# A change to a kernel

A Trainium2 kernel in Tile. Each change is traced through the code before it is run; then its result is given, and at the end why.

## The inputs

From the reference program:

~~~python
kernel_name = 'mk_sandwich_d2_jaxref_r8_b8f403'
~~~

The reference program's inputs, by name, type and shape:

~~~text
L0_attn_x: float32 [4, 1024, 128]
L0_attn_W_in: float32 [512, 128]
L0_attn_conv_w: float32 [256, 1, 3]
L0_attn_conv_b: float32 [256]
L0_attn_W_xproj: float32 [40, 256]
L0_attn_W_dt: float32 [256, 8]
L0_attn_b_dt: float32 [256]
L0_attn_A_log: float32 [256, 16]
L0_attn_D: float32 [256]
L0_attn_W_out: float32 [128, 256]
L0_ffn_gate_w: float32 [8, 128]
L0_ffn_W1: float32 [8, 128, 512]
L0_ffn_b1: float32 [8, 512]
L0_ffn_W2: float32 [8, 512, 128]
L0_ffn_b2: float32 [8, 128]
L0_ffn_sW1: float32 [128, 512]
L0_ffn_sb1: float32 [512]
L0_ffn_sW2: float32 [512, 128]
L0_ffn_sb2: float32 [128]
L1_attn_Wq: float32 [128, 512]
L1_attn_Wkv: float32 [128, 1024]
L1_attn_Wout: float32 [512, 128]
L1_attn_lambda_q1: float32 [32]
L1_attn_lambda_k1: float32 [32]
L1_attn_lambda_q2: float32 [32]
L1_attn_lambda_k2: float32 [32]
L1_attn_gamma: float32 [64]
L1_ffn_ln1_w: float32 [128]
L1_ffn_ln1_b: float32 [128]
L1_ffn_ln2_w: float32 [128]
L1_ffn_ln2_b: float32 [128]
L1_ffn_smha_sim: float32 [128, 8]
L1_ffn_smha_gates: float32 [8]
L1_ffn_q_proj: float32 [8, 128, 128]
L1_ffn_k_proj: float32 [8, 128, 128]
L1_ffn_v_proj: float32 [8, 128, 128]
L1_ffn_o_proj: float32 [8, 128, 128]
L1_ffn_moe_sim: float32 [128, 8]
L1_ffn_moe_gates: float32 [8]
L1_ffn_w1: float32 [8, 128, 128]
L1_ffn_w2: float32 [8, 128, 128]
~~~

## The kernel

This version passes the check below.

~~~python
import math
from contextlib import ExitStack
import concourse.bass as bass
import concourse.tile as tile
from concourse import mybir
from concourse._compat import with_exitstack
from concourse.masks import make_causal_mask, make_identity
F32 = mybir.dt.float32
AF = mybir.ActivationFunctionType
ALU = mybir.AluOpType
AX = mybir.AxisListType
PSUM = bass.MemoryType.PSUM
DRAM = bass.MemoryType.DRAM
P = 128
B, T, C = 4, 1024, 128
NB = T // P
HALF = 512
LN_EPS = 1e-5
NS, DTR, DE = 16, 8, 256
NPROJ = DTR + 2 * NS
E, FF = 8, 512
NK = FF // P
H, HD = 8, 32
LAMBDA_INIT = 0.8 - 0.6 * math.exp(-0.3 * 1)
RMS_EPS = 1e-8
V_CW, V_CB, V_BDT, V_D, V_A = 0, 3, 4, 5, 6
NV = V_A + NS
def bc(ap, shape):
    return ap.unsqueeze(len(shape) - 1).to_broadcast(shape)
@with_exitstack
def model_kernel(ctx: ExitStack, tc: tile.TileContext, a: dict, out: bass.AP, phases: int = 4):
    nc = tc.nc
    const = ctx.enter_context(tc.tile_pool(name="const", bufs=1))
    small = ctx.enter_context(tc.tile_pool(name="small", bufs=3))
    x_d = a["x"].rearrange("b (n p) c -> b p n c", p=P)
    out_d = out.rearrange("b (n p) c -> b p n c", p=P)
    xs = [const.tile([P, NB, C], F32, name=f"x{b}") for b in range(B)]
    nc.sync.dma_start(xs[0], x_d[0])
    wa = tc.alloc_tile_pool(name="wa", bufs=1, side="right")
    def load(pool, name, shape, src, eng):
        t = pool.tile(shape, F32, name=name)
        eng.dma_start(t, src)
        return t
    vec = load(wa, "vec", [P, 2, NV], a["vec"].rearrange("(h p) v -> p h v", p=P), nc.scalar)
    w_in = load(wa, "w_in", [P, 2 * DE * 1], a["w_in"][:, 0 : 2 * DE], nc.scalar)
    w_x = load(wa, "w_x", [P, 2, NPROJ], a["w_x"].rearrange("(h p) r -> p h r", p=P), nc.scalar)
    w_dt = load(wa, "w_dt", [DTR, DE], a["w_dt"], nc.scalar)
    w_o = load(wa, "w_o", [P, 2, C], a["w_o"].rearrange("(h p) c -> p h c", p=P), nc.scalar)
    for b in range(1, B):
        nc.sync.dma_start(xs[b], x_d[b])
    gate_w = load(wa, "gate_w", [P, E], a["gate_w"], nc.sync)
    b1 = load(wa, "b1", [P, (E + 1) * NK], a["b1"], nc.sync)
    b2 = load(wa, "b2", [E + 1, C], a["b2"], nc.sync)
    w1 = wa.tile([P, E + 1, FF], F32, name="w1")
    w2 = wa.tile([P, E + 1, NK, C], F32, name="w2")
    nc.sync.dma_start(w1[:, 0:E, :], a["w1"].rearrange("e c f -> c e f"))
    nc.sync.dma_start(w1[:, E, :], a["sw1"])
    nc.sync.dma_start(w2[:, 0:E, :, :], a["w2"].rearrange("e (k p) c -> p e k c", p=P))
    nc.sync.dma_start(w2[:, E, :, :], a["sw2"].rearrange("(k p) c -> p k c", p=P))
    ident = const.tile([P, P], F32, name="ident")
    make_identity(nc, ident)
    eps = const.tile([P, 1], F32, name="eps")
    nc.vector.memset(eps, LN_EPS)
    before = const.tile([P, E, E], F32, name="before")
    nc.vector.memset(before, 0.0)
    for e in range(1, E):
        nc.vector.memset(before[:, e, 0:e], 1.0)
    sel = const.tile([E + 1, E, P], F32, name="sel")
    nc.vector.tensor_copy(sel, bc(ident[0 : E + 1, 0:E], [E + 1, E, P]))
    def ln_stats(src, n):
        st = small.tile([P, NB, 6], F32, name="ln_st")
        mv = small.tile([P, NB, 2], F32, name="ln_mv")
        for i in range(n):
            nc.vector.bn_stats(st[:, i, :], src[:, i, :])
            nc.vector.bn_aggr(mv[:, i, :], st[:, i, :])
        sd = small.tile([P, NB], F32, name="ln_sd")
        nc.scalar.activation(sd[:, 0:n], mv[:, 0:n, 1], AF.Sqrt, bias=eps)
        rs = small.tile([P, NB], F32, name="ln_rs")
        nc.vector.reciprocal(rs[:, 0:n], sd[:, 0:n])
        return mv, rs
    def layernorm(dst, src, n):
        mv, rs = ln_stats(src, n)
        for i in range(n):
            nc.vector.tensor_scalar(
                dst[:, i, :], src[:, i, :], mv[:, i, 0:1], rs[:, i : i + 1], ALU.subtract, ALU.mult
            )
    def add_layernorm(dst, src, n, pool):
        y = pool.tile([P, n, C], F32, name="ln_y")
        layernorm(y, src, n)
        nc.vector.tensor_tensor(dst, dst, y, ALU.add)
    def transpose_blocks(dst, src, n, pool, tag):
        for g in range(0, n, 4):
            ps = pool.tile([P, HALF], F32, name="tr_ps", tag=tag)
            m = min(4, n - g)
            for i in range(m):
                nc.tensor.transpose(ps[:, i * P : (i + 1) * P], src[:, g + i, :], ident)
            nc.scalar.copy(dst[:, g * P : (g + m) * P], ps[:, 0 : m * P])
    def top2(dst, v, n, pool):
        shape = [P, n, E, E]
        other = v.unsqueeze(2).to_broadcast(shape)
        own = v.unsqueeze(3).to_broadcast(shape)
        gt = pool.tile(shape, F32, name="t2_gt")
        eq = pool.tile(shape, F32, name="t2_eq")
        nc.vector.tensor_tensor(gt, other, own, ALU.is_gt)
        nc.vector.tensor_tensor(eq, other, own, ALU.is_equal)
        nc.vector.tensor_tensor(eq, eq, before.unsqueeze(1).to_broadcast(shape), ALU.mult)
        nc.vector.tensor_tensor(gt, gt, eq, ALU.add)
        rank = pool.tile([P, n, E], F32, name="t2_rank")
        nc.vector.tensor_reduce(rank, gt, AX.X, ALU.add)
        nc.vector.tensor_single_scalar(dst, rank, 2.0, ALU.is_lt)
    def normalized(dst, w, n, pool):
        s = pool.tile([P, n], F32, name="nm_s")
        nc.vector.tensor_reduce(s, w, AX.X, ALU.add)
        r = pool.tile([P, n], F32, name="nm_r")
        nc.vector.reciprocal(r, s)
        nc.vector.tensor_tensor(dst, w, bc(r, [P, n, E]), ALU.mult)
    with ExitStack() as ph:
        p1 = ph.enter_context(tc.tile_pool(name="m1", bufs=1))
        p2 = ph.enter_context(tc.tile_pool(name="m2", bufs=2))
        ps = ph.enter_context(tc.tile_pool(name="m_ps", bufs=4, space=PSUM))
        ps_y = ph.enter_context(tc.tile_pool(name="m_psy", bufs=1, space=PSUM))
        dr = ph.enter_context(tc.tile_pool(name="m_dram", bufs=2, space=DRAM))
        neg_a = wa.tile([P, 2, NS], F32, name="neg_a")
        nc.scalar.activation(neg_a, vec[:, :, V_A : V_A + NS], AF.Exp)
        nc.vector.tensor_scalar_mul(neg_a, neg_a, -1.0)
        for b in range(B):
            xn = p1.tile([P, NB, C], F32, name="m_xn")
            layernorm(xn, xs[b], NB)
            xnT = p1.tile([P, T], F32, name="m_xnT")
            transpose_blocks(xnT, xn, NB, ps, "mps")
            u = p1.tile([P, 2, T + 2], F32, name="m_u")
            nc.gpsimd.memset(u[:, :, 0:1], 0.0)
            nc.gpsimd.memset(u[:, :, T + 1 : T + 2], 0.0)
            zs = p2.tile([P, 2, T], F32, name="m_zs")
            for j in range(4):
                for h in range(2):
                    cols = slice(h * HALF, (h + 1) * HALF)
                    pp = ps.tile([P, HALF], F32, name="m_pp", tag="mps")
                    nc.tensor.matmul(pp, w_in[:, j * P : (j + 1) * P], xnT[:, cols], start=True, stop=True)
                    if j < 2:
                        nc.vector.tensor_copy(u[:, j, 1 + h * HALF : 1 + (h + 1) * HALF], pp)
                    else:
                        nc.scalar.activation(zs[:, j - 2, cols], pp, AF.Silu)
            uc = p2.tile([P, 2, T], F32, name="m_uc")
            for j in range(2):
                cv = p2.tile([P, T], F32, name="m_cv", tag="m_tmp")
                nc.vector.tensor_scalar_mul(cv, u[:, j, 0:T], vec[:, j, V_CW : V_CW + 1])
                for k in range(1, 3):
                    nc.vector.scalar_tensor_tensor(
                        cv, u[:, j, k : k + T], vec[:, j, V_CW + k : V_CW + k + 1], cv, ALU.mult, ALU.add
                    )
                nc.scalar.activation(uc[:, j, :], cv, AF.Silu, bias=vec[:, j, V_CB : V_CB + 1])
            proj = p1.tile([NPROJ, T], F32, name="m_proj")
            for h in range(2):
                cols = slice(h * HALF, (h + 1) * HALF)
                pp = ps.tile([P, HALF], F32, name="m_pp", tag="mps")
                for j in range(2):
                    nc.tensor.matmul(pp[0:NPROJ, :], w_x[:, j, :], uc[:, j, cols], start=j == 0, stop=j == 1)
                nc.scalar.copy(proj[:, cols], pp[0:NPROJ, :])
            bc_d = dr.tile([NPROJ, T], F32, name="m_bcd")
            nc.sync.dma_start(bc_d, proj)
            delta = p2.tile([P, 2, T], F32, name="m_delta")
            du = p2.tile([P, 2, T], F32, name="m_du")
            for j in range(2):
                ex = p2.tile([P, T], F32, name="m_ex", tag="m_tmp")
                lg = p2.tile([P, T], F32, name="m_lg", tag="m_lg", bufs=1)
                bdt = vec[:, j, V_BDT : V_BDT + 1]
                for h in range(2):
                    cols = slice(h * HALF, (h + 1) * HALF)
                    pp = ps.tile([P, HALF], F32, name="m_pp", tag="mps")
                    nc.tensor.matmul(pp, w_dt[:, j * P : (j + 1) * P], proj[0:DTR, cols], start=True, stop=True)
                    nc.scalar.activation(ex[:, cols], pp, AF.Abs, bias=bdt)
                    nc.vector.tensor_scalar(delta[:, j, cols], pp, bdt, 0.0, ALU.add, ALU.max)
                nc.scalar.activation(ex, ex, AF.Exp, scale=-1.0)
                nc.scalar.activation(lg, ex, AF.Ln, bias=1.0)
                nc.vector.tensor_tensor(delta[:, j, :], delta[:, j, :], lg, ALU.add)
                nc.vector.tensor_scalar(lg, ex, 1.0, -1.0, ALU.add, ALU.add)
                nc.vector.tensor_tensor(ex, ex, lg, ALU.subtract)
                nc.vector.tensor_tensor(delta[:, j, :], delta[:, j, :], ex, ALU.add)
                nc.vector.tensor_tensor(du[:, j, :], delta[:, j, :], uc[:, j, :], ALU.mult)
            y_ps = [ps_y.tile([P, T], F32, name=f"m_y{j}") for j in range(2)]
            for n in range(NS):
                bt = p2.tile([P, T], F32, name="m_bt")
                nc.sync.dma_start(bt, bc_d[DTR + n, :].partition_broadcast(P))
                ct = p2.tile([P, T], F32, name="m_ct")
                nc.sync.dma_start(ct, bc_d[DTR + NS + n, :].partition_broadcast(P))
                for j in range(2):
                    da = p2.tile([P, T], F32, name="m_da")
                    nc.scalar.activation(da, delta[:, j, :], AF.Exp, scale=neg_a[:, j, n : n + 1])
                    hb = p2.tile([P, T], F32, name="m_hb")
                    nc.vector.tensor_tensor(hb, du[:, j, :], bt, ALU.mult)
                    hh = p2.tile([P, T], F32, name="m_hh")
                    nc.vector.tensor_tensor_scan(hh, da, hb, 0.0, ALU.mult, ALU.add)
                    nc.vector.tensor_tensor(hb, hh, ct, ALU.mult)
                    for h in range(2):
                        cols = slice(h * HALF, (h + 1) * HALF)
                        nc.tensor.matmul(y_ps[j][:, cols], ident, hb[:, cols], start=n == 0, stop=n == NS - 1)
            y = uc
            for j in range(2):
                nc.vector.scalar_tensor_tensor(
                    y[:, j, :], uc[:, j, :], vec[:, j, V_D : V_D + 1], y_ps[j], ALU.mult, ALU.add
                )
                nc.vector.tensor_tensor(y[:, j, :], y[:, j, :], zs[:, j, :], ALU.mult)
            for g in range(2):
                po = ps.tile([P, 4, C], F32, name="m_po", tag="mps")
                for i in range(4):
                    t0 = (g * 4 + i) * P
                    for j in range(2):
                        nc.tensor.matmul(po[:, i, :], y[:, j, t0 : t0 + P], w_o[:, j, :], start=j == 0, stop=j == 1)
                add_layernorm(xs[b][:, g * 4 : g * 4 + 4, :], po, 4, small)
    wb = ctx.enter_context(tc.tile_pool(name="wb", bufs=1, reuse_waits="tile"))
    w_q = load(wb, "w_q", [P, 2 * H * HD], a["w_q"], nc.sync)
    w_kv = load(wb, "w_kv", [P, 4 * H * HD], a["w_kv"], nc.sync)
    w_out = load(wb, "w_out", [P, 4, C], a["w_out"].rearrange("(k p) c -> p k c", p=P), nc.sync)
    lams = load(wb, "lams", [P, 4, HD], a["lams"].partition_broadcast(P).rearrange("p (k d) -> p k d", k=4), nc.sync)
    gam = load(wb, "gam", [P, 1], a["gam"].unsqueeze(1), nc.sync)
    lnw = load(wb, "lnw", [P, 4, C], a["lnw"].partition_broadcast(P).rearrange("p (k d) -> p k d", k=4), nc.sync)
    sims = load(wb, "sims", [P, 2 * E], a["sims"], nc.sync)
    gates = load(wb, "gates", [P, 2 * E], a["gates"].partition_broadcast(P), nc.sync)
    ew = {}
    for nm in ("q_proj", "k_proj", "v_proj", "o_proj", "e_w1", "e_w2"):
        ew[nm] = load(wb, nm, [P, E, P], a[nm].rearrange("e c h -> c e h"), nc.sync)
    def expert_bcast(combT, e, cols, pool, tag):
        k = combT.shape[0]
        bp = pool.tile([P, HALF], F32, name="eb_ps", tag=tag)
        nc.tensor.matmul(bp, sel[0:k, e, :], combT[:, cols], start=True, stop=True)
        return bp
    def comb_transpose(dst, src, k, pool, tag):
        for g in range(2):
            tp = pool.tile([P, HALF], F32, name="ct_ps", tag=tag)
            for i in range(4):
                nc.tensor.transpose(tp[0:k, i * P : (i + 1) * P], src[:, g * 4 + i, :], ident)
            nc.scalar.copy(dst[:, g * HALF : (g + 1) * HALF], tp[0:k, :])
    with ExitStack() as ph:
        p1 = ph.enter_context(tc.tile_pool(name="f1", bufs=1))
        p2 = ph.enter_context(tc.tile_pool(name="f2", bufs=2))
        p3 = ph.enter_context(tc.tile_pool(name="f3", bufs=3))
        ps_h = ph.enter_context(tc.tile_pool(name="f_psh", bufs=3, space=PSUM))
        ps_b = ph.enter_context(tc.tile_pool(name="f_psb", bufs=2, space=PSUM))
        ps_y = ph.enter_context(tc.tile_pool(name="f_psy", bufs=2, space=PSUM))
        ps_t = ph.enter_context(tc.tile_pool(name="f_pst", bufs=1, space=PSUM))
        for b in range(B if phases > 1 else 0):
            xn = p2.tile([P, NB, C], F32, name="f_xn")
            layernorm(xn, xs[b], NB)
            xnT = p2.tile([P, T], F32, name="f_xnT")
            transpose_blocks(xnT, xn, NB, ps_t, "fpt")
            lg = ps_t.tile([P, NB, E], F32, name="f_lg", tag="fpt")
            for i in range(NB):
                nc.tensor.matmul(lg[:, i, :], xnT[:, i * P : (i + 1) * P], gate_w, start=True, stop=True)
            mx = p1.tile([P, NB], F32, name="f_mx")
            nc.vector.tensor_reduce(mx, lg, AX.X, ALU.max)
            pr = p1.tile([P, NB, E], F32, name="f_pr")
            nc.vector.tensor_tensor(pr, lg, bc(mx, [P, NB, E]), ALU.subtract)
            nc.scalar.activation(pr, pr, AF.Exp)
            s2 = p1.tile([P, NB, E], F32, name="f_s2")
            top2(s2, pr, NB, p1)
            nc.vector.tensor_tensor(pr, pr, s2, ALU.mult)
            comb = p1.tile([P, NB, E + 1], F32, name="f_comb")
            nc.vector.memset(comb[:, :, E : E + 1], 1.0)
            normalized(comb[:, :, 0:E], pr, NB, p1)
            combT = p2.tile([E + 1, T], F32, name="f_combT")
            comb_transpose(combT, comb, E + 1, ps_t, "fpt")
            for h in range(2):
                cols = slice(h * HALF, (h + 1) * HALF)
                yp = ps_y.tile([P, HALF], F32, name="f_yp")
                nc.tensor.matmul(yp, b2, combT[:, cols], start=True, stop=False)
                def up(e):
                    ht = p3.tile([P, NK, HALF], F32, name="f_ht")
                    for k in range(NK):
                        hp = ps_h.tile([P, HALF], F32, name="f_hp")
                        nc.tensor.matmul(hp, w1[:, e, k * P : (k + 1) * P], xnT[:, cols], start=True, stop=True)
                        i = e * NK + k
                        nc.scalar.activation(ht[:, k, :], hp, AF.Gelu, bias=b1[:, i : i + 1])
                    if e < E:
                        bp = expert_bcast(combT, e, cols, ps_b, "fpb")
                        nc.vector.tensor_tensor(ht, ht, bp.unsqueeze(1).to_broadcast([P, NK, HALF]), ALU.mult)
                    return ht
                ht = up(0)
                for e in range(E + 1):
                    nxt = up(e + 1) if e < E else None
                    for k in range(NK):
                        nc.tensor.matmul(
                            yp, w2[:, e, k, :], ht[:, k, :], start=False, stop=e == E and k == NK - 1
                        )
                    ht = nxt
                yT = p2.tile([P, 4, P], F32, name="f_yT")
                nc.vector.tensor_copy(yT.rearrange("p a c -> p (a c)"), yp)
                tp = ps_t.tile([P, 4, C], F32, name="f_tp", tag="fpt")
                for i in range(4):
                    nc.tensor.transpose(tp[:, i, :], yT[:, i, :], ident)
                add_layernorm(xs[b][:, h * 4 : h * 4 + 4, :], tp, 4, small)
    wa.release()
    with ExitStack() as ph:
        p1 = ph.enter_context(tc.tile_pool(name="d1", bufs=1))
        p2 = ph.enter_context(tc.tile_pool(name="d2", bufs=2))
        ps_s = ph.enter_context(tc.tile_pool(name="d_pss", bufs=3, space=PSUM))
        ps_t = ph.enter_context(tc.tile_pool(name="d_pst", bufs=1, space=PSUM))
        ps_v = ph.enter_context(tc.tile_pool(name="d_psv", bufs=1, space=PSUM))
        lm = p1.tile([P, 2, HD], F32, name="d_lm")
        nc.vector.tensor_tensor(lm, lams[:, 0:4:2, :], lams[:, 1:4:2, :], ALU.mult)
        le = p1.tile([P, 2], F32, name="d_le")
        nc.vector.tensor_reduce(le, lm, AX.X, ALU.add)
        nc.scalar.activation(le, le, AF.Exp)
        nlam = p1.tile([P, 1], F32, name="d_nlam")
        nc.vector.tensor_tensor(nlam, le[:, 1:2], le[:, 0:1], ALU.subtract)
        nc.vector.tensor_scalar_add(nlam, nlam, -LAMBDA_INIT)
        rows = p1.tile([P, 4], F32, name="d_rows")
        nc.vector.memset(rows, 0.0)
        for r in range(4):
            nc.vector.memset(rows[r * HD : (r + 1) * HD, r : r + 1], 1.0)
        for k in range(4):
            nc.vector.tensor_scalar(w_out[:, k, :], w_out[:, k, :], gam, 1.0 - LAMBDA_INIT, ALU.mult, ALU.mult)
        for b in range(B if phases > 2 else 0):
            xn = p1.tile([P, NB, C], F32, name="d_xn")
            layernorm(xn, xs[b], NB)
            xnT = p1.tile([P, T], F32, name="d_xnT")
            transpose_blocks(xnT, xn, NB, ps_v, "dpv")
            qT = p1.tile([P, 4, T], F32, name="d_qT")
            kT = p1.tile([P, 4, T], F32, name="d_kT")
            for j in range(4):
                for h in range(2):
                    cols = slice(h * HALF, (h + 1) * HALF)
                    for dst, w, sc in ((qT, w_q, HD**-0.5), (kT, w_kv, 1.0)):
                        pp = ps_v.tile([P, HALF], F32, name="d_pp", tag="dpv")
                        nc.tensor.matmul(pp, w[:, j * P : (j + 1) * P], xnT[:, cols], start=True, stop=True)
                        nc.vector.tensor_scalar_mul(dst[:, j, cols], pp, sc)
            v = p1.tile([P, NB, 2 * H * HD], F32, name="d_v")
            for i in range(NB):
                pp = ps_v.tile([P, HALF], F32, name="d_pp", tag="dpv")
                nc.tensor.matmul(pp, xnT[:, i * P : (i + 1) * P], w_kv[:, 2 * H * HD :], start=True, stop=True)
                nc.scalar.copy(v[:, i, :], pp)
            oT = p1.tile([P, 4, T], F32, name="d_oT")
            r12 = p1.tile([P, NB, H, 2], F32, name="d_r12")
            def head_queries(h):
                qz = []
                for s in range(2):
                    j, r = (2 * h + s) // 4, (2 * h + s) % 4
                    t = p2.tile([P, T], F32, name="d_qz", bufs=4)
                    nc.scalar.mul(t, qT[:, j, :], rows[:, r : r + 1])
                    qz.append(t)
                return qz
            def scores(h, qb, qz):
                pe, se = [], small.tile([P, 2], F32, name="d_se", bufs=6)
                for s in range(2):
                    sp = ps_s.tile([P, T], F32, name="d_sp")
                    for c in range(2):
                        cols = slice(c * HALF, (c + 1) * HALF)
                        nc.tensor.matmul(
                            sp[:, cols],
                            qz[s][:, qb * P : (qb + 1) * P],
                            kT[:, h // 2, cols],
                            start=True,
                            stop=True,
                        )
                    m = small.tile([P, 1], F32, name="d_m", bufs=6)
                    nc.vector.tensor_reduce(m, sp, AX.X, ALU.max, negate=True)
                    pt = p2.tile([P, T], F32, name=f"d_pt{s}", tag=f"d_pt{s}", bufs=3 - s)
                    nc.scalar.activation(pt, sp, AF.Exp, bias=m, accum_out=se[:, s : s + 1])
                    pe.append(pt)
                rr = r12[:, qb, h, :]
                nc.vector.reciprocal(rr, se)
                cf = small.tile([P, 1], F32, name="d_cf", bufs=6)
                nc.vector.tensor_scalar(cf, rr[:, 1:2], se[:, 0:1], nlam, ALU.mult, ALU.mult)
                nc.vector.scalar_tensor_tensor(pe[0], pe[1], cf, pe[0], ALU.mult, ALU.add)
                return pe[0]
            def values(h, qb, pw, wT):
                qi = qb % 4
                for c in range(2):
                    tp = ps_t.tile([P, 4, P], F32, name="d_tp")
                    for i in range(4):
                        kb = c * 4 + i
                        nc.tensor.transpose(tp[:, i, :], pw[:, kb * P : (kb + 1) * P], ident)
                    nc.scalar.copy(wT[:, c * 4 : c * 4 + 4, qi * P : (qi + 1) * P], tp)
                if qi < 3:
                    return
                o0 = h % 2 * 64
                op = ps_v.tile([P, HALF], F32, name="d_op", tag="dpv")
                for kb in range(NB):
                    nc.tensor.matmul(
                        op[o0 : o0 + 64, :],
                        v[:, kb, h * 64 : (h + 1) * 64],
                        wT[:, kb, :],
                        start=kb == 0,
                        stop=kb == NB - 1,
                    )
                q0 = (qb - 3) * P
                nc.vector.tensor_copy(oT[o0 : o0 + 64, h // 2, q0 : q0 + HALF], op[o0 : o0 + 64, :])
            wait, wT = None, None
            for h in range(H):
                qz = head_queries(h)
                for qb in range(NB):
                    pw = scores(h, qb, qz)
                    if wait is not None:
                        values(*wait)
                    if qb % 4 == 0:
                        wT = p2.tile([P, NB, HALF], F32, name="d_wT")
                    wait = (h, qb, pw, wT)
            values(*wait)
            at = qT.rearrange("p j t -> p (j t)").rearrange("p (n h d) -> p n h d", h=H, d=2 * HD)
            ss = p1.tile([P, NB, H], F32, name="d_ss")
            for i in range(NB):
                tp = ps_v.tile([P, H, 2 * HD], F32, name="d_tp2", tag="dpv")
                for j in range(4):
                    nc.tensor.transpose(tp[:, 2 * j : 2 * j + 2, :].rearrange("p a c -> p (a c)"), oT[:, j, i * P : (i + 1) * P], ident)
                nc.vector.tensor_tensor(at[:, i, :, :], tp, bc(r12[:, i, :, 0], [P, H, 2 * HD]), ALU.mult)
                sq = p2.tile([P, H, 2 * HD], F32, name="d_sq", tag="d_pt1")
                nc.scalar.activation(sq, at[:, i, :, :], AF.Square)
                nc.vector.tensor_reduce(ss[:, i, :], sq, AX.X, ALU.add)
            nc.scalar.activation(ss, ss, AF.Sqrt, scale=1.0 / (2 * HD))
            nc.vector.tensor_scalar_add(ss, ss, RMS_EPS)
            rn = p1.tile([P, NB, H], F32, name="d_rn")
            nc.vector.reciprocal(rn, ss)
            aT = oT
            for i in range(NB):
                nc.vector.tensor_tensor(at[:, i, :, :], at[:, i, :, :], bc(rn[:, i, :], [P, H, 2 * HD]), ALU.mult)
                tp = ps_v.tile([P, 4, P], F32, name="d_tp3", tag="dpv")
                for j in range(4):
                    nc.tensor.transpose(tp[:, j, :], at[:, i, 2 * j : 2 * j + 2, :].rearrange("p a c -> p (a c)"), ident)
                nc.scalar.copy(aT[:, :, i * P : (i + 1) * P], tp)
            for g in range(2):
                po = ps_v.tile([P, 4, C], F32, name="d_po", tag="dpv")
                for i in range(4):
                    t0 = (g * 4 + i) * P
                    for j in range(4):
                        nc.tensor.matmul(po[:, i, :], aT[:, j, t0 : t0 + P], w_out[:, j, :], start=j == 0, stop=j == 3)
                add_layernorm(xs[b][:, g * 4 : g * 4 + 4, :], po, 4, small)
    with ExitStack() as ph:
        p1 = ph.enter_context(tc.tile_pool(name="r1", bufs=1))
        p2 = ph.enter_context(tc.tile_pool(name="r2", bufs=2))
        ps = ph.enter_context(tc.tile_pool(name="r_ps", bufs=4, space=PSUM))
        ps_2 = ph.enter_context(tc.tile_pool(name="r_ps2", bufs=2, space=PSUM))
        causal = p1.tile([P, P], F32, name="causal")
        make_causal_mask(nc, causal, mask_val=-3.0e38)
        ones = p1.tile([P, P], F32, name="ones")
        nc.vector.memset(ones, 1.0)
        sq = p1.tile([P, 2 * E], F32, name="r_sq")
        nc.vector.tensor_tensor(sq, sims, sims, ALU.mult)
        cs = ps.tile([P, 2 * E], F32, name="r_cs", tag="rps")
        nc.tensor.matmul(cs, ones, sq, start=True, stop=True)
        nc.scalar.activation(sq, cs, AF.Sqrt)
        nc.vector.tensor_scalar_max(sq, sq, 1e-12)
        rq = p1.tile([P, 2 * E], F32, name="r_rq")
        nc.vector.reciprocal(rq, sq)
        simn = p1.tile([P, 2 * E], F32, name="r_simn")
        nc.vector.tensor_tensor(simn, sims, rq, ALU.mult)
        nc.scalar.activation(gates, gates, AF.Sigmoid)
        def affine(t, k):
            for o, op in ((0, ALU.mult), (1, ALU.add)):
                w = lnw[:, k + o, :].unsqueeze(1).to_broadcast([P, NB, C])
                nc.vector.tensor_tensor(t, t, w, op)
        def gating(rw, nT, n, k):
            sq = p2.tile([P, NB, C], F32, name="g_sq", tag="r_big")
            nc.scalar.activation(sq, n, AF.Square)
            nn = p1.tile([P, NB], F32, name="g_nn")
            nc.vector.tensor_reduce(nn, sq, AX.X, ALU.add)
            nc.scalar.activation(nn, nn, AF.Sqrt)
            nc.vector.tensor_scalar_max(nn, nn, 1e-12)
            rn = p1.tile([P, NB], F32, name="g_rn")
            nc.vector.reciprocal(rn, nn)
            lp = ps.tile([P, NB, E], F32, name="g_lp", tag="rps")
            for i in range(NB):
                nc.tensor.matmul(lp[:, i, :], nT[:, i * P : (i + 1) * P], simn[:, k * E : (k + 1) * E], start=True, stop=True)
            l = p1.tile([P, NB, E], F32, name="g_l")
            nc.vector.tensor_tensor(l, lp, bc(rn, [P, NB, E]), ALU.mult)
            nc.vector.tensor_tensor(l, l, gates[:, k * E : (k + 1) * E].unsqueeze(1).to_broadcast([P, NB, E]), ALU.subtract)
            on = p1.tile([P, NB, E], F32, name="g_on")
            nc.vector.tensor_single_scalar(on, l, 0.0, ALU.is_gt)
            no = p1.tile([P, NB], F32, name="g_no")
            nc.vector.tensor_reduce(no, on, AX.X, ALU.max)
            nc.vector.tensor_single_scalar(no, no, 0.0, ALU.is_equal)
            t2 = p1.tile([P, NB, E], F32, name="g_t2")
            top2(t2, l, NB, p1)
            nc.vector.tensor_tensor(t2, t2, bc(no, [P, NB, E]), ALU.mult)
            nc.vector.tensor_tensor(on, on, t2, ALU.max)
            nc.vector.tensor_scalar_max(l, l, 0.0)
            nc.scalar.activation(l, l, AF.Exp)
            nc.vector.tensor_tensor(l, l, on, ALU.mult)
            normalized(rw, l, NB, p1)
        SC = P**-0.5
        for b in range(B if phases > 3 else 0):
            xin = p1.tile([P, NB, C], F32, name="r_xin", bufs=2)
            layernorm(xin, xs[b], NB)
            n1 = p1.tile([P, NB, C], F32, name="r_n", bufs=2)
            layernorm(n1, xin, NB)
            affine(n1, 0)
            nT = p1.tile([P, T], F32, name="r_nT", bufs=2)
            transpose_blocks(nT, n1, NB, ps, "rps")
            rw = p1.tile([P, NB, E], F32, name="r_rw", bufs=2)
            gating(rw, nT, n1, 0)
            def scaled_T(dst, src, i):
                sc = p2.tile([P, E, C], F32, name="r_sc", tag="r_big")
                nc.vector.tensor_tensor(
                    sc, src.unsqueeze(1).to_broadcast([P, E, C]), bc(rw[:, i, :], [P, E, C]), ALU.mult
                )
                tp = ps_2.tile([P, E, P], F32, name="r_tp", tag="rps2")
                for e in range(E):
                    nc.tensor.transpose(tp[:, e, :], sc[:, e, :], ident)
                nc.scalar.copy(dst, tp)
            nsT = p1.tile([P, E, T], F32, name="r_nsT")
            for i in range(NB):
                scaled_T(nsT[:, :, i * P : (i + 1) * P], n1[:, i, :], i)
            qkv = {}
            for nm in ("q_proj", "k_proj", "v_proj"):
                t = p1.tile([P, T], F32, name=f"r_{nm}")
                for h in range(2):
                    cols = slice(h * HALF, (h + 1) * HALF)
                    pp = ps.tile([P, HALF], F32, name="r_pp", tag="rps")
                    for e in range(E):
                        nc.tensor.matmul(pp, ew[nm][:, e, :], nsT[:, e, cols], start=e == 0, stop=e == E - 1)
                    nc.vector.tensor_copy(t[:, cols], pp)
                qkv[nm] = t
            q, k = qkv["q_proj"], qkv["k_proj"]
            v = p1.tile([P, NB * P], F32, name="r_v", bufs=2)
            transpose_blocks(v, qkv["v_proj"].rearrange("p (n c) -> p n c", c=P), NB, ps, "rps")
            hs = p1.tile([P, NB, C], F32, name="r_hs", bufs=2)
            for qb in range(NB):
                nk = (qb + 1) * P
                sp = ps_2.tile([P, T], F32, name="r_sp", tag="rps2")
                for c in range(0, nk, HALF):
                    cols = slice(c, min(c + HALF, nk))
                    nc.tensor.matmul(sp[:, cols], q[:, qb * P : nk], k[:, cols], start=True, stop=True)
                nc.vector.tensor_tensor(sp[:, qb * P : nk], sp[:, qb * P : nk], causal, ALU.add)
                m = small.tile([P, 1], F32, name="r_m")
                nc.vector.tensor_reduce(m, sp[:, 0:nk], AX.X, ALU.max)
                nc.vector.tensor_scalar_mul(m, m, -SC)
                pt = p2.tile([P, T], F32, name="r_pt")
                se = small.tile([P, 1], F32, name="r_se")
                nc.scalar.activation(pt[:, 0:nk], sp[:, 0:nk], AF.Exp, bias=m, scale=SC, accum_out=se)
                ri = small.tile([P, 1], F32, name="r_ri")
                nc.vector.reciprocal(ri, se)
                tp = ps_2.tile([P, T], F32, name="r_tp", tag="rps2")
                for kb in range(qb + 1):
                    nc.tensor.transpose(tp[:, kb * P : (kb + 1) * P], pt[:, kb * P : (kb + 1) * P], ident)
                pT = p2.tile([P, T], F32, name="r_pT")
                nc.scalar.copy(pT[:, 0:nk], tp[:, 0:nk])
                op = ps.tile([P, P], F32, name="r_op", tag="rps")
                for kb in range(qb + 1):
                    kc = slice(kb * P, (kb + 1) * P)
                    nc.tensor.matmul(op, pT[:, kc], v[:, kc], start=kb == 0, stop=kb == qb)
                at = p2.tile([P, P], F32, name="r_at")
                nc.vector.tensor_scalar_mul(at, op, ri)
                asT = p2.tile([P, E, P], F32, name="r_asT")
                scaled_T(asT, at, qb)
                po = ps.tile([P, C], F32, name="r_po", tag="rps")
                for e in range(E):
                    nc.tensor.matmul(po, asT[:, e, :], ew["o_proj"][:, e, :], start=e == 0, stop=e == E - 1)
                nc.vector.tensor_tensor(hs[:, qb, :], po, xin[:, qb, :], ALU.add)
            n2 = p1.tile([P, NB, C], F32, name="r_n", bufs=2)
            layernorm(n2, hs, NB)
            affine(n2, 2)
            nT = p1.tile([P, T], F32, name="r_nT", bufs=2)
            transpose_blocks(nT, n2, NB, ps, "rps")
            rw2 = p1.tile([P, NB, E], F32, name="r_rw2", bufs=2)
            gating(rw2, nT, n2, 1)
            rT = p1.tile([E, T], F32, name="r_rT", bufs=2)
            comb_transpose(rT, rw2, E, ps, "rps")
            for h in range(2):
                cols = slice(h * HALF, (h + 1) * HALF)
                yp = ps_2.tile([P, HALF], F32, name="r_yp", tag="rps2")
                def up(e):
                    ip = ps.tile([P, HALF], F32, name="r_ip", tag="rps")
                    nc.tensor.matmul(ip, ew["e_w1"][:, e, :], nT[:, cols], start=True, stop=True)
                    it = p2.tile([P, HALF], F32, name="r_it", bufs=3)
                    nc.scalar.activation(it, ip, AF.Gelu)
                    bp = expert_bcast(rT, e, cols, ps, "rps")
                    nc.vector.tensor_tensor(it, it, bp, ALU.mult)
                    return it
                it = up(0)
                for e in range(E):
                    nxt = up(e + 1) if e < E - 1 else None
                    nc.tensor.matmul(yp, ew["e_w2"][:, e, :], it, start=e == 0, stop=e == E - 1)
                    it = nxt
                yT = p2.tile([P, 4, P], F32, name="r_yT")
                nc.vector.tensor_copy(yT.rearrange("p a c -> p (a c)"), yp)
                tp = ps.tile([P, 4, C], F32, name="r_tp2", tag="rps")
                for i in range(4):
                    nc.tensor.transpose(tp[:, i, :], yT[:, i, :], ident)
                blk = slice(h * 4, h * 4 + 4)
                nc.vector.tensor_tensor(hs[:, blk, :], hs[:, blk, :], tp, ALU.add)
                add_layernorm(xs[b][:, blk, :], hs[:, blk, :], 4, small)
                nc.sync.dma_start(out_d[b, :, blk, :], xs[b][:, blk, :])
        if phases < 4:
            for b in range(B):
                nc.sync.dma_start(out_d[b], xs[b])
def kernel(**inputs):
    import numpy as np
    import concourse.bacc as bacc
    from concourse.bass_utils import run_bass_kernel_spmd as run
    def L0(n):
        return np.asarray(inputs["L0_" + n])
    def L1(n):
        return np.asarray(inputs["L1_" + n])
    w_x = L0("attn_W_xproj")
    nb = 2 * NS
    arrays = {
        "x": L0("attn_x"),
        "w_in": L0("attn_W_in").T,
        "vec": np.concatenate(
            [
                L0("attn_conv_w")[:, 0, :],
                L0("attn_conv_b")[:, None],
                L0("attn_b_dt")[:, None],
                L0("attn_D")[:, None],
                L0("attn_A_log"),
            ],
            axis=1,
        ),
        "w_x": np.concatenate([w_x[nb:], w_x[:nb]], axis=0).T,
        "w_dt": L0("attn_W_dt").T,
        "w_o": L0("attn_W_out").T,
        "gate_w": L0("ffn_gate_w").T,
        "w1": L0("ffn_W1"),
        "sw1": L0("ffn_sW1"),
        "b1": np.concatenate([L0("ffn_b1"), L0("ffn_sb1")[None]], axis=0).reshape(-1, P).T,
        "w2": L0("ffn_W2"),
        "sw2": L0("ffn_sW2"),
        "b2": np.concatenate([L0("ffn_b2"), L0("ffn_sb2")[None]], axis=0),
        "w_q": L1("attn_Wq"),
        "w_kv": L1("attn_Wkv"),
        "w_out": L1("attn_Wout"),
        "lams": np.concatenate([L1("attn_lambda_" + n) for n in ("q1", "k1", "q2", "k2")]),
        "gam": np.concatenate([L1("attn_gamma")] * 2),
        "lnw": np.concatenate([L1("ffn_" + n) for n in ("ln1_w", "ln1_b", "ln2_w", "ln2_b")]),
        "sims": np.concatenate([L1("ffn_smha_sim"), L1("ffn_moe_sim")], axis=1),
        "gates": np.concatenate([L1("ffn_smha_gates"), L1("ffn_moe_gates")]),
        "q_proj": L1("ffn_q_proj"),
        "k_proj": L1("ffn_k_proj"),
        "v_proj": L1("ffn_v_proj"),
        "o_proj": L1("ffn_o_proj"),
        "e_w1": L1("ffn_w1"),
        "e_w2": L1("ffn_w2"),
    }
    arrays = {n: np.ascontiguousarray(v) for n, v in arrays.items()}
    nc = bacc.Bacc("TRN2", target_bir_lowering=False, num_devices=1)
    args = {
        n: nc.dram_tensor(f"in_{n}_dram", v.shape, mybir.dt.from_np(v.dtype), kind="ExternalInput").ap()
        for n, v in arrays.items()
    }
    res = nc.dram_tensor("out_dram", (B, T, C), F32, kind="ExternalOutput").ap()
    with tile.TileContext(nc) as tc:
        model_kernel(tc, args, res)
    r = run(nc, [{f"in_{n}_dram": v for n, v in arrays.items()}], core_ids=[0])
    return r.results[0]["out_dram"]
~~~

## The check

Each version is built for the chip and then run in the instruction-level simulator with its race detector on. The run must end, and the outputs must be finite and agree with the reference within bounds. A version can fail by a data race, a semaphore race, a deadlock, NaN or inf, wrong values, a read of memory that it has not written, or a refusal by the build. The simulator fills memory that was never written with NaN and refuses most reads of bytes that still belong to an earlier tile. Tile gives a tile its slot at its first write; tiles of one tag take their slots in the order in which the code first writes them, while other ready work may be reordered; a deadlock over slots is found when the kernel is built. The race detector takes semaphore waits and drains, with what follows from them, as order. Queue order serves between TensorE's matmuls and transposes, except in the row-tile case below; on another engine it does not order a compute instruction's write after an earlier compute instruction's read, whatever the distance. It also counts as data races, when nothing orders them, two engines on one PSUM bank and 32-partition quadrant, reads included; two matmuls from different row tiles of one tiling mode into one bank and quadrant; and two Pool instructions in which different Q7 cores both read or both write the same 16 partitions, the cores being counted from each operand's start partition. A wait on an engine's compute instruction covers its earlier compute instructions. Most reads of SBUF or PSUM bytes last written under another tensor's name are refused, padding included.

## Change 1, to the kernel above

~~~diff
--- before.py
+++ after.py
@@ -477,7 +477,7 @@
             nc.vector.tensor_tensor(l, l, on, ALU.mult)
             normalized(rw, l, NB, p1)
         SC = P**-0.5
-        for b in range(B if phases > 3 else 0):
+        def batch(b):
             xin = p1.tile([P, NB, C], F32, name="r_xin", bufs=2)
             layernorm(xin, xs[b], NB)
             n1 = p1.tile([P, NB, C], F32, name="r_n", bufs=2)
@@ -487,6 +487,7 @@
             transpose_blocks(nT, n1, NB, ps, "rps")
             rw = p1.tile([P, NB, E], F32, name="r_rw", bufs=2)
             gating(rw, nT, n1, 0)
+            yield
             def scaled_T(dst, src, i):
                 sc = p2.tile([P, E, C], F32, name="r_sc", tag="r_big")
                 nc.vector.tensor_tensor(
@@ -499,9 +500,11 @@
             nsT = p1.tile([P, E, T], F32, name="r_nsT")
             for i in range(NB):
                 scaled_T(nsT[:, :, i * P : (i + 1) * P], n1[:, i, :], i)
+                if i % 4 == 3:
+                    yield
             qkv = {}
             for nm in ("q_proj", "k_proj", "v_proj"):
-                t = p1.tile([P, T], F32, name=f"r_{nm}")
+                t = p1.tile([P, T], F32, name=f"r_{nm}", bufs=1 if nm == "v_proj" else 2)
                 for h in range(2):
                     cols = slice(h * HALF, (h + 1) * HALF)
                     pp = ps.tile([P, HALF], F32, name="r_pp", tag="rps")
@@ -509,10 +512,11 @@
                         nc.tensor.matmul(pp, ew[nm][:, e, :], nsT[:, e, cols], start=e == 0, stop=e == E - 1)
                     nc.vector.tensor_copy(t[:, cols], pp)
                 qkv[nm] = t
+                yield
             q, k = qkv["q_proj"], qkv["k_proj"]
             v = p1.tile([P, NB * P], F32, name="r_v", bufs=2)
             transpose_blocks(v, qkv["v_proj"].rearrange("p (n c) -> p n c", c=P), NB, ps, "rps")
-            hs = p1.tile([P, NB, C], F32, name="r_hs", bufs=2)
+            hs = xin
             for qb in range(NB):
                 nk = (qb + 1) * P
                 sp = ps_2.tile([P, T], F32, name="r_sp", tag="rps2")
@@ -545,6 +549,7 @@
                 for e in range(E):
                     nc.tensor.matmul(po, asT[:, e, :], ew["o_proj"][:, e, :], start=e == 0, stop=e == E - 1)
                 nc.vector.tensor_tensor(hs[:, qb, :], po, xin[:, qb, :], ALU.add)
+                yield
             n2 = p1.tile([P, NB, C], F32, name="r_n", bufs=2)
             layernorm(n2, hs, NB)
             affine(n2, 2)
@@ -554,6 +559,7 @@
             gating(rw2, nT, n2, 1)
             rT = p1.tile([E, T], F32, name="r_rT", bufs=2)
             comb_transpose(rT, rw2, E, ps, "rps")
+            yield
             for h in range(2):
                 cols = slice(h * HALF, (h + 1) * HALF)
                 yp = ps_2.tile([P, HALF], F32, name="r_yp", tag="rps2")
@@ -570,6 +576,8 @@
                     nxt = up(e + 1) if e < E - 1 else None
                     nc.tensor.matmul(yp, ew["e_w2"][:, e, :], it, start=e == 0, stop=e == E - 1)
                     it = nxt
+                    if e % 4 == 3:
+                        yield
                 yT = p2.tile([P, 4, P], F32, name="r_yT")
                 nc.vector.tensor_copy(yT.rearrange("p a c -> p (a c)"), yp)
                 tp = ps.tile([P, 4, C], F32, name="r_tp2", tag="rps")
@@ -579,6 +587,17 @@
                 nc.vector.tensor_tensor(hs[:, blk, :], hs[:, blk, :], tp, ALU.add)
                 add_layernorm(xs[b][:, blk, :], hs[:, blk, :], 4, small)
                 nc.sync.dma_start(out_d[b, :, blk, :], xs[b][:, blk, :])
+        AHEAD = 4
+        live, b = [], 0
+        last = B if phases > 3 else 0
+        while live or b < last:
+            if b < last and (not live or live[-1][1] >= AHEAD):
+                live.append([batch(b), 0])
+                b += 1
+            for g in list(live):
+                g[1] += 1
+                if next(g[0], g) is g:
+                    live.remove(g)
         if phases < 4:
             for b in range(B):
                 nc.sync.dma_start(out_d[b], xs[b])
~~~

### Trace

Step 1. The hunks in order.
- `for b in range(...)` becomes `def batch(b):`, a generator. The body is unchanged where not listed.
- A `yield` after `gating(rw, nT, n1, 0)`.
- A `yield` in the `scaled_T` loop at i = 3 and i = 7.
- `r_q_proj` and `r_k_proj` take `bufs=2`, `r_v_proj` keeps 1; a `yield` after each of the three.
- `hs = xin` replaces the tile `r_hs` (bufs=2).
- A `yield` after each `qb`.
- A `yield` after `comb_transpose(rT, ...)`.
- A `yield` at e = 3 and e = 7 in each `h` of the expert loop.
- A driver with `AHEAD = 4` steps every live generator once a round.

Step 2. Python mechanics. `next(g[0], g) is g` uses the list as sentinel; a `yield` returns None, so a generator is removed only when exhausted. `up` and `scaled_T` close over locals of their own generator frame (`cols`, `nT`, `rw`, `rT`), and each frame changes `cols` only in its own `h` loop. Batches share the pools and the constants, which are written before the loop; of `xs` and `out_d` each batch touches only its own `b`. The tracing itself goes through.

Step 3. Space. `[P, T]` F32 is 4096 bytes per partition. Two more buffers for q and k add 8192 bytes. `r_hs` with two buffers of `NB * C * 4` = 4096 bytes takes away 8192. The net is zero, so nothing new is refused for space.

Step 4. `hs = xin` as values. The write is `nc.vector.tensor_tensor(hs[:, qb, :], po, xin[:, qb, :], ALU.add)`: output and one input are the same elements, elementwise with exact overlap. Each `xin[:, qb, :]` has no later reader wanting the old value: `n1` was made from `xin` in the first part, and attention reads `n1` only through `nsT` and `rw`. The values therefore stay right. What does change is lifetime: `xin` is now accessed until `add_layernorm(xs[b][:, blk, :], hs[:, blk, :], 4, small)` in h = 1, the last piece of the batch. In the old code its last reader was the `qb` = 7 addition.

Step 5. How many pieces a batch has. Piece 1 ends after gating. Pieces 2 and 3 are the `scaled_T` halves. Pieces 4, 5, 6 are q, k, v. Pieces 7 to 14 are qb 0 to 7, piece 7 also holding the transposes of v. Piece 15 holds `n2`, `affine`, the second `nT`, `rw2` and `rT`. Pieces 16 to 19 end at the expert yields, and piece 20 ends the generator. That is 19 yields and 20 calls of `next`.

Step 6. Who is live when. Round 1 appends batch 0 and its count becomes 1. At round 4 the count is 4. Round 5 sees `live[-1][1] >= AHEAD`, appends batch 1, and traces piece 5 of batch 0, then piece 1 of batch 1. At round 8 batch 1 has count 4. Round 9 appends batch 2: piece 9 of batch 0, piece 5 of batch 1, piece 1 of batch 2. Round 13 appends batch 3: piece 13 of batch 0, 9 of batch 1, 5 of batch 2, 1 of batch 3. Batch 0 finishes only in round 20. Four batches are live together, although the persistent tiles have `bufs=2`.

Step 7. Does the third live batch find a slot for `r_xin`? `xin = p1.tile([P, NB, C], F32, name="r_xin", bufs=2)`. Batch 0 takes one slot in round 1 and batch 1 the other in round 5. Batch 2 first writes its `xin` in round 9 through `layernorm(xin, xs[b], NB)`. It needs batch 0's tile released. By step 4 that release follows piece 20 of batch 0, traced in round 20.

This alone need not be fatal, because ready work may be reordered: batch 0's pieces 10 to 20 could be scheduled ahead of the blocked write. The question is whether they depend on anything queued behind that write.

Step 8. Tag order. In piece 1 of batch 2, after `xin`, the code traces `layernorm(n1, xin, NB)`, which reads `xin` and first writes the `r_n` tile. In round 15, piece 15 of batch 0 does `n2 = p1.tile([P, NB, C], F32, name="r_n", bufs=2)` and `layernorm(n2, hs, NB)`. The tags are equal and both default to `r_n`. The first write of batch 2's `n1` (round 9) comes before the first write of batch 0's `n2` (round 15), so it must be made first. The chain is:
- batch 2 `n1` needs batch 2 `xin` written;
- batch 2 `xin` needs batch 0 `xin` released;
- that release needs batch 0's final `hs` accesses, which need `rw2`, `nT` and so `n2` of batch 0;
- batch 0 `n2` must be first written after batch 2 `n1`.
This is a closed cycle.

Step 9. Is the cycle dependent on that one tag? Tag `rps` closes it sooner. Piece 1 of batch 2 calls `transpose_blocks(nT, n1, NB, ps, "rps")`, whose PSUM tiles are first written from `n1`. Batch 0's round 10 piece allocates `r_op` and `r_po` under `rps` later in the code. They wait behind a tile that cannot be written. The tag `ln_st` in `small` does the same: the second `ln_stats` of batch 2 reads the unwritten `xin`, and batch 0's piece 15 wants `ln_st` afterwards. More buffers free in `rps` (4) or `small` (3) do not help, since the obstacle is order rather than count.

Step 10. Could batch 0's `xin` be released earlier by another reading? Its last readers are in `nc.vector.tensor_tensor(hs[:, blk, :], hs[:, blk, :], tp, ALU.add)` and the following `add_layernorm`, for h = 1. Both are traced after round 15, so no earlier release exists. Batch 1's slot is held longer still.

Step 11. Remaining places, briefly. Batch 0's `yp` is held across yields in `rps2` with two slots, while other batches' `sp` and `tp` pass through the second; batch 1, four pieces behind, is in its `qb` loop at that time, and `sp` ends at the Exp before `tp` is written, so that alone cycles through one slot. `nsT` (one buffer) ends at piece 6 of its batch, while batch 1's piece 2 falls in round 6 after batch 0's piece 6 is traced, so its order is consistent. Neither matters beside step 8. No race is reached, since Tile draws the waits and the schedule is never completed.

Step 12. Weighing. The values, the space and the Python are sound as traced. The slot cycle over `r_xin`, closed by the order of `r_n`, `rps` and `ln_st`, holds on every schedule and is met while the kernel is built. The forecast is a deadlock over slots, with the third batch's `xin` as the blocked first write.

Verdict before the run: it deadlocks (chance of passing: 3 in 100).

### Result

The version deadlocked.

~~~text
DeadlockException: Deadlock detected!
Tile r_xin_15220 (needed by I-15243, InstTensorScalarPtr from kernel.py::84) is waiting for a slot of tag 'r_xin' (without tag= or offset=, a tile's tag is its name) of pool 'r1' (bufs=2); all of that tag's slots are held by r_xin_14530, r_xin_14792.
If the tiles on a line above must be live at the same time, raise bufs= for their tag or give some of them another tag.
  line 659, in kernel: with tile.TileContext(nc) as tc:
~~~

## Trying a fix

Steps 6 to 8 found this: r_xin_15220 is likely batch 2's, held off by batches 0 and 1 (r_xin_14530, r_xin_14792). More r_xin buffers alone would leave r_rw, held pieces 1 to 14, short. Twenty pieces over two buffers need a spacing of ten.

~~~diff
--- before.py
+++ after.py
@@ -588,5 +588,5 @@
                 add_layernorm(xs[b][:, blk, :], hs[:, blk, :], 4, small)
                 nc.sync.dma_start(out_d[b, :, blk, :], xs[b][:, blk, :])
-        AHEAD = 4
+        AHEAD = 10
         live, b = [], 0
         last = B if phases > 3 else 0
~~~

Batch 2 now starts in round 21, after batch 0's piece 20 in round 20, so at most two batches are live. r_rw, r_q_proj and r_k_proj then hold at most two tiles, and nsT and r_v_proj one. An open yp leaves one rps2 slot, through which sp and the two tp tiles pass in turn. Space is unchanged. The remaining risk is a fault that the build's deadlock hid, and it looks small. Chance of passing: 93 in 100.

The patched version passed the check.

The pass confirms that a spacing of ten lets two batches share the two-buffer tags; the patched version was not run on a chip. It cures the fault and keeps the generators. It gives up overlap: at most two batches are live, and batch 0's pieces 1 to 10 are traced beside none. The driver still sets no limit on `len(live)`, so two more yields could bring the fault back. That `r_rw` would fall short was read from the code, not run.

## Why change 1 failed

The rule that decides the case is in the check's text: tiles of one tag are first written in the order in which the code writes them, so, on a tag that both still have to write, an older batch cannot overtake a younger one whose first write is blocked.

In the first kernel batches were traced one after another, and `r_hs` was a tile of its own, so an `xin` ended with the `qb` loop of its batch. The message gives the slot wait only; the tags that close the cycle are read from the code.

On a chip. The build stops while the instructions are being ordered, so no program exists and nothing reaches a chip.

The trace in hindsight. The forecast was right. Steps 6 to 8 decided it. Recounted, 19 yields, 20 calls, rounds 5, 9 and 13, and the net zero of 8192 bytes against 8192 all hold.

Step 2 has one false statement: "each frame changes `cols` only in its own `h` loop". The `qb` loop also assigns it, in `cols = slice(c, min(c + HALF, nk))`. This is harmless, since `up` runs only after its own `h` loop has set `cols` again. Step 11 is also not exact: batch 0's `yp` of h = 1 is still held in round 19, when batch 1 is in piece 15, past its `qb` loop. This is harmless too, since piece 15 takes no tile of tag `rps2`.

The message confirms the blocked tile's tag and that two tiles hold its slots. The pass of the patched version settles the doubts over space, `hs = xin` as values, and a `yp` held across yields with two batches live.

To carry over. When sequential batches are turned into interleaved generators, compare the `bufs` of each tag with how many of its tiles are held at once across the yields, whether to a batch's end or only part of the way. Where they are too few, check whether an older batch, before it can release its tile, must still first-write a tile of a tag already queued behind the blocked one.
